# A change to a kernel

A Trainium2 kernel in raw Bass for eight cores. Each change is traced through the code before it is run; then its result is given, and at the end why.

## The inputs

From the reference program:

~~~python
kernel_name = 'mk_seq_postln_d1_jaxref_r8_9bd5e5'
_drawn_inputs = setup_inputs
def setup_inputs(seed: int=0):
    np.random.seed(seed)
    _w = jnp.asarray
    def _L0_attn_setup():
        import jax, jax.numpy as jnp
        import numpy as np
        B, S, E, H = (2, 256, 128, 16)
        D = E // H
        key = jax.random.key(seed)
        k1, k2, k3 = jax.random.split(key, 3)
        x = jax.random.normal(k1, (B, S, E), dtype=jnp.float32)
        lim_qkv = np.sqrt(6.0 / (E + 3 * E)).astype(np.float32)
        lim_out = np.sqrt(6.0 / (E + E)).astype(np.float32)
        w_qkv = jax.random.uniform(k2, (E, 3 * E), jnp.float32, -lim_qkv, lim_qkv)
        w_out = jax.random.uniform(k3, (E, E), jnp.float32, -lim_out, lim_out)
        return {'x': x, 'w_qkv': w_qkv, 'w_out': w_out}
    _L0_attn_in = _L0_attn_setup()
    def _L0_ffn_setup():
        import jax, jax.numpy as jnp
        import numpy as np
        E, H, I, K = (8, 128, 256, 2)
        B, S = (4, 256)
        key = jax.random.key(seed)
        k1, k2, k3, k4 = jax.random.split(key, 4)
        x = jax.random.normal(k1, (B, S, H), dtype=jnp.float32)
        router_w = jax.random.uniform(k2, (E, H), dtype=jnp.float32, minval=-1.0, maxval=1.0) / np.sqrt(H).astype(np.float32)
        w13 = jax.random.normal(k3, (E, H, 2 * I), dtype=jnp.float32) * 0.02
        w2 = jax.random.normal(k4, (E, I, H), dtype=jnp.float32) * 0.02
        return {'x': x, 'router_w': router_w, 'w13': w13, 'w2': w2}
    _L0_ffn_in = _L0_ffn_setup()
    _d = {'L0_attn_x': _L0_attn_in['x'], 'L0_attn_w_qkv': _L0_attn_in['w_qkv'], 'L0_attn_w_out': _L0_attn_in['w_out'], 'L0_ffn_router_w': _L0_ffn_in['router_w'], 'L0_ffn_w13': _L0_ffn_in['w13'], 'L0_ffn_w2': _L0_ffn_in['w2']}
    _x0 = _d['L0_attn_x']
    _d['L0_attn_x'] = jax.random.normal(jax.random.fold_in(jax.random.key(seed), 1), (4, 1024, 128), dtype=_x0.dtype)
    del _x0
    return _d
def setup_inputs(seed=0):
    import zlib
    import numpy as np
    out = dict(_drawn_inputs(seed))
    spreads = {}
    factors = {'L0_ffn_router_w': 8.0, 'L0_ffn_w13': 8.0, 'L0_ffn_w2': 8.0}
    for name, (base, spread) in spreads.items():
        noise = np.random.default_rng([zlib.crc32(name.encode()), seed]).standard_normal(out[name].shape)
        drawn = base * np.exp(spread * noise) if base else spread * noise
        out[name] = jnp.asarray(drawn.astype(out[name].dtype))
    for name, factor in factors.items():
        out[name] = (out[name] * factor).astype(out[name].dtype)
    return out
~~~

## The kernel

This version passes the check below.

~~~python
from contextlib import ExitStack
import concourse.bass as bass
from concourse import mybir
F32 = mybir.dt.float32
BF16 = mybir.dt.bfloat16
F32R = mybir.dt.float32r
U32 = mybir.dt.uint32
ALU = mybir.AluOpType
ACT = mybir.ActivationFunctionType
AX_X = mybir.AxisListType.X
CORES = 8
P = 128
B, S, E = 4, 1024, 128
H, D = 16, 8
OWN = B * S // CORES
BANK = 512
GROUPS = 2
G = OWN // GROUPS
GT = G // P
KEY_TILES = S // P
PAIRS = H // 2
PGS = GROUPS * PAIRS
QH = 4
QUADS = GROUPS * H // QH
KT = 2
PER_PAIR = KEY_TILES // KT
PER_QUAD = 2 * PER_PAIR
ENTRIES = PGS * PER_PAIR
SCALE = float(D) ** -0.5
EPS = 1e-5
PARTS = 2
Q_PART = [0, 0, 1]
K_PART = [0, 1, 0]
TERMS = len(Q_PART)
STRIDE = TERMS + 1
SLOT = STRIDE * D
SLOTS = P // SLOT
DEPTH = H // SLOTS
ROW_GROUPS = [(0, 1), (1, 2), (2, 4)]
AHEAD = 10
TURN_AFTER = 2
IDLE_FIRST, IDLE_STEP, IDLE_MORE = 32, 6, 3
IDLE_UNTIL = 8
IDLE_COLS = 256
UNITS = 2 * GT
LAG = 2
PBUF = 4
VCOLS = 32
NX, NI = 8, 256
TAKEN = 2
BLOCKS = NI // P
STEPS = GROUPS * NX
DLAG = 4
HBUF = 6
SILUS = 4
SLAG = 2
NORMS = 2 * GROUPS * GT
MINUS_ONES = -1.0058441162109375
def slot_of(pair):
    quad, odd = divmod(pair, 2)
    return 2 * (quad % 2), 2 * (quad // 2) + odd
def head_columns():
    head_at = {}
    for pair in range(PAIRS):
        slot, at = slot_of(pair)
        for head in range(2):
            head_at[slot + head, at] = 2 * pair + head
    return [head_at[slot, at] * D + d for half in range(0, DEPTH, 2) for slot in range(SLOTS) for d in range(D) for at in range(half, half + 2)]
def rows_of_heads():
    return [[float(row // SLOT), float(row % SLOT)] for row in range(P)]
def fill_order():
    fills = []
    for n in range(-AHEAD, ENTRIES):
        if n >= 0:
            fills.append(("scores", n))
        if n + AHEAD < ENTRIES:
            fills.append(("maxima", n + AHEAD))
    return fills
FILLS = fill_order()
FILL_OF = {fill: i for i, fill in enumerate(FILLS)}
BUFFERS = 3
def buffer_of(kind, n):
    return (FILL_OF[kind, n] + BUFFERS - 1) % BUFFERS
def fill_before(kind, n):
    i = FILL_OF[kind, n] - BUFFERS
    return FILLS[i] if i >= 0 else None
def turn_step(pg):
    return (pg + 1) * UNITS - AHEAD + TURN_AFTER
def pair_turned_at(n):
    return [pg for pg in range(PGS) if turn_step(pg) == n]
def need(engine, semaphore, count):
    if count > 0:
        engine.wait_ge(semaphore, count)
def post_ln_block(nc, head_rows, xT, xres, w_qkv, w_out, router_t, w13, w2, out):
    share_scratch = nc.dram_tensor("share_scratch", (GROUPS, NX * GT, P), F32).ap()
    with ExitStack() as ctx:
        def sb(name, shape, dt=F32):
            return ctx.enter_context(nc.sbuf_tensor(name, shape, dt))
        def bank(name, columns=BANK):
            return ctx.enter_context(nc.psum_tensor(name, [P, columns], F32))
        def sem(name):
            return ctx.enter_context(nc.semaphore(name))
        ident = sb("ident", [P, P])
        ident_r = sb("ident_r", [P, P], F32R)
        minus_half = sb("minus_half", [P, NORMS])
        expert = sb("expert", [P, NX])
        wqkv_sb = sb("wqkv_sb", [P, 3 * E])
        wout_sb = sb("wout_sb", [P, E])
        router_sb = sb("router_sb", [P, NX])
        w13_hi = sb("w13_hi", [P, NX, 2 * NI], F32R)
        w13_lo = sb("w13_lo", [P, NX, 2 * NI], F32R)
        w2_sb = sb("w2_sb", [P, NX, BLOCKS, E])
        w13_in = sb("w13_in", [P, WBUF, 2 * NI])
        zero_sb = sb("zero_sb", [P, IDLE_COLS], BF16)
        head_rows_sb = sb("head_rows_sb", [P, 2])
        QX = sb("QX", [P, DEPTH, OWN], F32R)
        KX = sb("KX", [P, DEPTH, S], F32R)
        VX = sb("VX", [P, KEY_TILES, H, VCOLS])
        probs = sb("probs", [P, PBUF, QH, G])
        maxima = sb("maxima", [P, 2, 2, 2, GT])
        row_max = sb("row_max", [P, 2, 2, GT])
        shift_sb = sb("shift_sb", [2 * GT, P], F32R)
        oT_sb = sb("oT_sb", [P, 2, P])
        inv_sum = sb("inv_sum", [P, QH, GT])
        att_sb = sb("att_sb", [P, GROUPS, GT, E])
        attT_sb = sb("attT_sb", [P, G])
        xres_sb = sb("xres_sb", [P, GROUPS, GT, E])
        res_sb = sb("res_sb", [P, GT, E])
        stats = sb("stats", [P, NORMS, 6])
        moment = sb("moment", [P, NORMS, 2])
        var = sb("var", [P, 2, NORMS])
        x1_sb = sb("x1_sb", [P, GT, E])
        x1T_sb = sb("x1T_sb", [P, G])
        x1T_hi = sb("x1T_hi", [P, GROUPS, G], F32R)
        x1T_lo = sb("x1T_lo", [P, GROUPS, G], F32R)
        ranked = sb("ranked", [P, GT, NX])
        ranked_at = sb("ranked_at", [P, GT, NX], U32)
        taken_at = sb("taken_at", [P, GT, TAKEN])
        taken = sb("taken", [P, GT, TAKEN, NX])
        prob = sb("prob", [P, GT, NX])
        weight = sb("weight", [P, 3, GT])
        taken_weight = sb("taken_weight", [P, GT, TAKEN])
        shares = sb("shares", [P, P // GT, GT])
        shares_sb = sb("shares_sb", [NX * GT, P])
        share_in = sb("share_in", [P, GROUPS, NX, G])
        out_sb = sb("out_sb", [P, GROUPS, GT, E])
        early = ExitStack()
        xT_sb = early.enter_context(nc.sbuf_tensor("xT_sb", [P, S], F32))
        q_parts = early.enter_context(nc.sbuf_tensor("q_parts", [P, PARTS, OWN], F32R))
        k_parts = early.enter_context(nc.sbuf_tensor("k_parts", [P, PARTS, S], F32R))
        early.close()
        silu_sb = sb("silu_sb", [P, SILUS, BLOCKS, G])
        hT = sb("hT", [P, HBUF, BLOCKS, G])
        yT_sb = sb("yT_sb", [P, G])
        wide = [bank(f"wide{i}", 2 * BANK) for i in range(BUFFERS)]
        psO = bank("psO")
        psM = bank("psM")
        psB = wide[0:2]
        psY = [wide[2][:, g * BANK:g * BANK + G] for g in range(GROUPS)]
        y_turned_in = [psM, psO]
        wqkv_in, x_in = [sem(f"{name}_weights_in") for name in "qkv"], [sem(f"x_in{i}") for i in range(2)]
        head_rows_in = sem("head_rows_in")
        weights_in, xres_in = sem("weights_in"), sem("xres_in")
        experts_in = [sem(f"experts_in{e}") for e in range(NX)]
        w_high, w_split = sem("w_high"), sem("w_split")
        ident_step, ident_ready, ident_rounded = sem("ident_step"), sem("ident_ready"), sem("ident_rounded")
        constants_ready, vx_ready = sem("constants_ready"), sem("vx_ready")
        zero_ready = sem("zero_ready")
        q_cleared, kx_cleared = sem("q_cleared"), sem("kx_cleared")
        projected, v_projected, v_kept = sem("projected"), sem("v_projected"), sem("v_kept")
        part_high, part_low = sem("part_high"), sem("part_low")
        k_rows_in, q_rows_in = ([sem(f"{name}_rows_in{i}") for i in range(len(ROW_GROUPS))] for name in "kq")
        keys_scored, max_done, row_max_ready = sem("keys_scored"), sem("max_done"), sem("row_max_ready")
        max_turned = sem("max_turned")
        shift_copied, shift_in = sem("shift_copied"), sem("shift_in")
        scores_ready, exp_done, pv_done = sem("scores_ready"), sem("exp_done"), sem("pv_done")
        out_copied, out_turned, normalized = sem("out_copied"), sem("out_turned"), sem("normalized")
        att_turned, attT_ready, proj_ready = sem("att_turned"), sem("attT_ready"), sem("proj_ready")
        residual_ready, var_ready, root_ready = sem("residual_ready"), sem("var_ready"), sem("root_ready")
        x1_ready, x1_turned = sem("x1_ready"), sem("x1_turned")
        x1T_ready, x1T_high, x1T_split = sem("x1T_ready"), sem("x1T_high"), sem("x1T_split")
        logits_ready, shifted_ready, ranked_ready, router_exp = sem("logits_ready"), sem("shifted_ready"), sem("ranked_ready"), sem("router_exp")
        gates_ready, shares_turned = sem("gates_ready"), sem("shares_turned")
        shares_copied, shares_stored = sem("shares_copied"), sem("shares_stored")
        shares_in = [sem(f"shares_in{g}") for g in range(GROUPS)]
        dve_step = sem("dve_step")
        gate_ready, up_ready, silu_done, up_used = sem("gate_ready"), sem("up_ready"), sem("silu_done"), sem("up_used")
        h_done = sem("h_done")
        y_ready, y_copied, y_turned = sem("y_ready"), sem("y_copied"), sem("y_turned")
        out_ready, out_stored = sem("out_ready"), sem("out_stored")
        SPLITS = [(k_parts[:, :, 0:BANK], wide[0][:, 0:BANK]), (k_parts[:, :, BANK:S], wide[0][:, BANK:2 * BANK]), (q_parts[:, :, :], psO[:, :])]
        K_SPLITS, ALL_SPLITS = 2, 3
        part_ready = [part_high, part_low]
        def lay_rows(engine, i, t, tile, parts, part, splits, laid):
            first, last = ROW_GROUPS[i]
            columns, pitch = parts.shape[2], parts.shape[1] * parts.shape[2]
            rows = tile[t:t + 1, first:first + 1, :].bitcast(F32)
            source = parts[first // 2 * (P // 2) + first % 2:, part, :].bitcast(F32)
            every = 2 // (last - first)
            engine.wait_ge(part_ready[part], splits)
            engine.dma_start(bass.AP(rows.tensor, rows.offset, [[STRIDE * DEPTH * columns, P // STRIDE], [columns, last - first], [1, columns]]),
                             bass.AP(source.tensor, source.offset, [[every * pitch, P // 2 // every], [1, columns]])).then_inc(laid[i], 16)
        def lay_q(engine, i, t):
            lay_rows(engine, i, t, QX, q_parts, Q_PART[t], ALL_SPLITS, q_rows_in)
        def lay_k(engine, i, t):
            lay_rows(engine, i, t, KX, k_parts, K_PART[t], K_SPLITS, k_rows_in)
        Q_TERMS = list(range(TERMS))
        K_TERMS = sorted(range(TERMS), key=lambda t: K_PART[t])
        block = ctx.enter_context(nc.Block())
        @block.sync
        def _(sp):
            sp.dma_start(wqkv_sb[:, E:2 * E], w_qkv[:, E:2 * E]).then_inc(wqkv_in[1], 16)
            sp.dma_start(xT_sb[:, 0:BANK], xT[:, 0:BANK]).then_inc(x_in[0], 16)
            sp.dma_start(wqkv_sb[:, 0:E], w_qkv[:, 0:E]).then_inc(wqkv_in[0], 16)
            sp.dma_start(xT_sb[:, BANK:S], xT[:, BANK:S]).then_inc(x_in[1], 16)
            sp.dma_start(wqkv_sb[:, 2 * E:3 * E], w_qkv[:, 2 * E:3 * E]).then_inc(wqkv_in[2], 16)
            sp.dma_start(head_rows_sb[:, :], head_rows).then_inc(head_rows_in, 16)
            def load_expert(e):
                sp.dma_start(w13_in[:, e % WBUF, :], w13[e]).then_inc(experts_in[e], 16)
                sp.dma_start(w2_sb[:, e, :, :], w2[e].rearrange("(k p) h -> p k h", p=P)).then_inc(experts_in[e], 16)
            for e in range(WBUF):
                load_expert(e)
            sp.wait_ge(kx_cleared, 1)
            sp.wait_ge(q_cleared, 1)
            for i in range(len(ROW_GROUPS)):
                for t in K_TERMS:
                    lay_k(sp, i, t)
                if i > 0:
                    for t in Q_TERMS:
                        lay_q(sp, i, t)
            sp.dma_start(wout_sb[:, :], w_out).then_inc(weights_in, 16)
            sp.dma_start(router_sb[:, :], router_t).then_inc(weights_in, 16)
            sp.dma_start(xres_sb[:, :, :, :], xres.rearrange("p (g t h) -> p g t h", g=GROUPS, t=GT)).then_inc(xres_in, 16)
            def load_shift(pg):
                g, pair = divmod(pg, PAIRS)
                slot, at = slot_of(pair)
                sp.wait_ge(shift_copied, pg + 1)
                row = slot * SLOT + TERMS
                first = QX[row:row + 1, at:at + 1, g * G:(g + 1) * G].bitcast(F32)
                sp.dma_start(bass.AP(first.tensor, first.offset, [[SLOT * DEPTH * OWN, 2], [P, GT], [1, P]]),
                             shift_sb[:, :].bitcast(F32)).then_inc(shift_in, 16)
            def spread_shares(g):
                sp.wait_ge(shares_copied, g + 1)
                sp.dma_start(share_scratch[g], shares_sb[:, :]).then_inc(shares_stored, 16)
                sp.wait_ge(shares_stored, (g + 1) * 16)
                for first, last in ((0, 2), (2, NX)):
                    row = share_scratch[g:g + 1, first * GT:last * GT, :].rearrange("o r p -> o (r p)")
                    sp.dma_start(share_in[:, g, first:last, :].rearrange("p e t -> p (e t)"),
                                 row.to_broadcast([P, (last - first) * G])).then_inc(shares_in[g], 16)
            for pg in range(PGS):
                load_shift(pg)
                if pg < NX - WBUF:
                    e = WBUF + pg
                    sp.wait_ge(w_split, e - WBUF + 1)
                    load_expert(e)
            for g in range(GROUPS):
                spread_shares(g)
            for g in range(GROUPS):
                sp.wait_ge(out_ready, g + 1)
                sp.dma_start(out[:, g * GT * E:(g + 1) * GT * E].rearrange("p (t h) -> p t h", t=GT),
                             out_sb[:, g, :, :]).then_inc(out_stored, 16)
            sp.wait_ge(out_stored, GROUPS * 16)
        @block.gpsimd
        def _(pool):
            nc.gpsimd.memset(KX[:, :, :].rearrange("p a t -> p (a t)").bitcast(F32), -1.0).then_inc(kx_cleared, 1)
            nc.gpsimd.memset(ident[:, :], 0.0).then_inc(ident_step, 1)
            pool.wait_ge(ident_step, 1)
            nc.gpsimd.affine_select(out=ident[:, :], in_=ident[:, :], compare_op=ALU.not_equal, fill=1.0, base=0,
                                    pattern=[[-1, P]], channel_multiplier=1).then_inc(ident_ready, 1)
            nc.gpsimd.memset(VX[:, :, :, :], 0.0).then_inc(ident_step, 1)
            pool.wait_ge(ident_step, 2)
            nc.gpsimd.memset(VX[:, :, :, D:D + 1], 1.0).then_inc(vx_ready, 1)
            pool.wait_ge(q_cleared, 1)
            for t in Q_TERMS:
                lay_q(pool, 0, t)
            nc.gpsimd.memset(minus_half[:, :], -0.5)
            for e in range(NX):
                nc.gpsimd.memset(expert[:, e:e + 1], float(e))
            nc.gpsimd.memset(shares[:, :, :], 0.0).then_inc(constants_ready, 1)
            def low_weights(e):
                pool.wait_ge(w_high, e + 1)
                nc.gpsimd.tensor_tensor(w13_lo[:, e, :], w13_in[:, e % WBUF, :], w13_hi[:, e, :].bitcast(F32), ALU.subtract).then_inc(w_split, 1)
            def root(n):
                pool.wait_ge(var_ready, n + 1)
                blocks = slice(n * GT, (n + 1) * GT)
                nc.gpsimd.tensor_tensor(var[:, 0, blocks], moment[:, blocks, 1], minus_half[:, blocks], ALU.pow).then_inc(root_ready, 1)
            def low_tokens(g):
                pool.wait_ge(x1T_high, g + 1)
                nc.gpsimd.tensor_tensor(x1T_lo[:, g, :], x1T_sb[:, :], x1T_hi[:, g, :].bitcast(F32), ALU.subtract).then_inc(x1T_split, 1)
            for e in range(NX):
                low_weights(e)
            root(0)
            low_tokens(0)
            root(1)
            low_tokens(1)
            root(2)
            root(3)
        @block.tensor
        def _(pe):
            def project(i):
                half, which = ((0, 1), (1, 1), (0, 0))[i]
                pe.wait_ge(wqkv_in[which], 16)
                pe.wait_ge(x_in[half], 16)
                nc.tensor.matmul(SPLITS[i][1], wqkv_sb[:, which * E:(which + 1) * E], xT_sb[:, half * BANK:(half + 1) * BANK],
                                 start=True, stop=True).then_inc(projected, 1)
            for i in range(len(SPLITS)):
                project(i)
            pe.wait_ge(wqkv_in[2], 16)
            for u in range(KEY_TILES):
                nc.tensor.matmul(wide[1][:, u * P:(u + 1) * P], xT_sb[:, u * P:(u + 1) * P], wqkv_sb[:, 2 * E:3 * E],
                                 start=True, stop=True).then_inc(v_projected, 1)
            def idle_products(count, target, adds=False):
                for _ in range(count):
                    nc.tensor.matmul(target, zero_sb[:, 0:P], zero_sb[:, 0:target.shape[1]], start=not adds, stop=not adds)
            def buffer_free(kind, n):
                former = fill_before(kind, n)
                if former is not None:
                    pe.wait_ge(exp_done if former[0] == "scores" else max_done, former[1] + 1)
            def score_max(m):
                pg, v = divmod(m, UNITS)
                g, pair = divmod(pg, PAIRS)
                tile, half = divmod(v, 2)
                slot, at = slot_of(pair)
                for i, (first, last) in enumerate(ROW_GROUPS):
                    if (g, v) == (0, 0) and slot == 0 and at == first:
                        pe.wait_ge(k_rows_in[i], TERMS * 16)
                        pe.wait_ge(q_rows_in[i], TERMS * 16)
                if m == 1:
                    pe.wait_ge(part_low, 2)
                if m == 2:
                    pe.wait_ge(v_kept, 2)
                buffer_free("maxima", m)
                target = wide[buffer_of("maxima", m)]
                for head in range(2):
                    rows = slice((slot + head) * SLOT, (slot + head + 1) * SLOT)
                    token = g * G + tile * P
                    last = nc.tensor.matmul(target[:, head * BANK:(head + 1) * BANK], QX[rows, at, token:token + P],
                                            KX[rows, at, half * BANK:(half + 1) * BANK], start=True, stop=True)
                last.then_inc(keys_scored, 1)
            def score(n):
                pg, j = divmod(n, PER_PAIR)
                g, pair = divmod(pg, PAIRS)
                slot, at = slot_of(pair)
                if j == 0:
                    pe.wait_ge(shift_in, (pg + 1) * 16)
                buffer_free("scores", n)
                target = wide[buffer_of("scores", n)]
                for k in range(KT):
                    keys = slice((j * KT + k) * P, (j * KT + k + 1) * P)
                    for head in range(2):
                        rows = slice((slot + head) * SLOT, (slot + head + 1) * SLOT)
                        last = nc.tensor.matmul(target[:, head * BANK + k * G:head * BANK + (k + 1) * G], KX[rows, at, keys],
                                                QX[rows, at, g * G:(g + 1) * G], start=True, stop=True)
                last.then_inc(scores_ready, 1)
            def times_v(n):
                pg, j = divmod(n, PER_PAIR)
                pair = pg % PAIRS
                pe.wait_ge(exp_done, n + 1)
                if j == 0:
                    need(pe, out_copied, pg)
                elif n < IDLE_UNTIL:
                    idle_products(IDLE_MORE, psO[:, pg % 2 * P:(pg % 2 + 1) * P], adds=True)
                for k in range(KT):
                    for head in range(2):
                        for t in range(GT):
                            at = (head * GT + t) * VCOLS
                            last = nc.tensor.matmul(psO[at:at + VCOLS, pg % 2 * P:(pg % 2 + 1) * P], VX[:, j * KT + k, 2 * pair + head, :],
                                                    probs[:, n % PBUF, head * KT + k, t * P:(t + 1) * P],
                                                    start=(j == 0 and k == 0), stop=(j == PER_PAIR - 1 and k == KT - 1))
                last.then_inc(pv_done, 1)
            misc_reader = []
            def take_misc(reader, count):
                if misc_reader:
                    pe.wait_ge(*misc_reader.pop())
                misc_reader.append((reader, count))
            def turn_max(pg):
                take_misc(shift_copied, pg + 1)
                pe.wait_ge(row_max_ready, pg + 1)
                nc.tensor.transpose(psM[0:2 * GT, 0:P], row_max[:, pg % 2].rearrange("p h t -> p (h t)"), ident[:, :]).then_inc(max_turned, 1)
            def turn_out(i):
                take_misc(normalized, i + 1)
                pe.wait_ge(out_copied, 2 * (i + 1))
                for odd in range(2):
                    last = nc.tensor.transpose(psM[:, odd * P:(odd + 1) * P], oT_sb[:, odd, :], ident[:, :])
                last.then_inc(out_turned, 1)
            def turn_att(g):
                take_misc(attT_ready, g + 1)
                pe.wait_ge(normalized, (g + 1) * QUADS // GROUPS)
                for t in range(GT):
                    last = nc.tensor.transpose(psM[:, t * P:(t + 1) * P], att_sb[:, g, t, :], ident[:, :])
                last.then_inc(att_turned, 1)
            def project_out(g):
                take_misc(residual_ready, g + 1)
                if g == 0:
                    pe.wait_ge(weights_in, 2 * 16)
                for t in range(GT):
                    last = nc.tensor.matmul(psM[:, t * P:(t + 1) * P], attT_sb[:, t * P:(t + 1) * P], wout_sb[:, :], start=True, stop=True)
                last.then_inc(proj_ready, 1)
            def turn_x1(g):
                take_misc(x1T_ready, g + 1)
                pe.wait_ge(x1_ready, g + 1)
                for t in range(GT):
                    last = nc.tensor.transpose(psM[:, t * P:(t + 1) * P], x1_sb[:, t, :], ident[:, :])
                last.then_inc(x1_turned, 1)
            def route(g):
                take_misc(ranked_ready, g + 1)
                for t in range(GT):
                    last = nc.tensor.matmul(psM[:, t * NX:(t + 1) * NX], x1T_sb[:, t * P:(t + 1) * P], router_sb[:, :], start=True, stop=True)
                last.then_inc(logits_ready, 1)
            def turn_shares(g):
                take_misc(shares_copied, g + 1)
                pe.wait_ge(gates_ready, g + 1)
                nc.tensor.transpose(psM[:, 0:P], shares[:, :, :].rearrange("p e t -> p (e t)"), ident[:, :]).then_inc(shares_turned, 1)
            def turn_y(g):
                if g == 0:
                    take_misc(out_ready, 1)
                pe.wait_ge(y_copied, g + 1)
                for t in range(GT):
                    last = nc.tensor.transpose(y_turned_in[g][:, t * P:(t + 1) * P], yT_sb[:, t * P:(t + 1) * P], ident[:, :])
                last.then_inc(y_turned, 1)
            pe.wait_ge(zero_ready, 1)
            pe.wait_ge(part_low, 3)
            idle_products(IDLE_FIRST, psO[:, 0:G])
            for n in range(-AHEAD, ENTRIES + LAG):
                if 0 <= n < ENTRIES:
                    score(n)
                if n + AHEAD < ENTRIES:
                    score_max(n + AHEAD)
                if n < LAG:
                    idle_products(IDLE_STEP, psO[:, 0:G])
                if n >= LAG:
                    times_v(n - LAG)
                for pg in pair_turned_at(n):
                    if pg == 0:
                        pe.wait_ge(ident_ready, 1)
                    turn_max(pg)
                if n > PER_QUAD and n % PER_QUAD == LAG + 1 and n < ENTRIES:
                    turn_out(n // PER_QUAD - 1)
                if n == AT_TURN:
                    turn_att(0)
                if n == AT_PROJECT:
                    project_out(0)
                if n == AT_X1:
                    turn_x1(0)
                if n == AT_ROUTE:
                    route(0)
                if n == AT_SHARES:
                    turn_shares(0)
            def three_passes(target, high, low, high_t, low_t):
                nc.tensor.matmul(target, high, high_t, start=True, stop=False)
                nc.tensor.matmul(target, high, low_t, start=False, stop=False)
                return nc.tensor.matmul(target, low, high_t, start=False, stop=True)
            def gate_or_up(f, which):
                g, e = divmod(f, NX)
                tokens = x1T_hi[:, g, :], x1T_lo[:, g, :]
                for blk in range(BLOCKS):
                    cols = slice(which * NI + blk * P, which * NI + (blk + 1) * P)
                    at = which * BANK + blk * G
                    last = three_passes(psB[f % 2][:, at:at + G], w13_hi[:, e, cols], w13_lo[:, e, cols], *tokens)
                return last
            def gate(f):
                if f % NX == 0:
                    pe.wait_ge(x1T_split, f // NX + 1)
                need(pe, silu_done, f - 1)
                gate_or_up(f, 0).then_inc(gate_ready, 1)
            def up(f):
                need(pe, up_used, f - 1)
                gate_or_up(f, 1).then_inc(up_ready, 1)
            def down(f):
                g, e = divmod(f, NX)
                y_bank = psY[g]
                if e == 0:
                    nc.tensor.matmul(y_bank, ident_r[:, :], x1T_hi[:, g, :], start=True, stop=False)
                    nc.tensor.matmul(y_bank, ident_r[:, :], x1T_lo[:, g, :], start=False, stop=False)
                pe.wait_ge(h_done, f + 1)
                for blk in range(BLOCKS):
                    last = nc.tensor.matmul(y_bank, w2_sb[:, e, blk, :], hT[:, f % HBUF, blk, :], start=False,
                                            stop=(e == NX - 1 and blk == BLOCKS - 1))
                last.then_inc(y_ready, 1)
            pe.wait_ge(exp_done, ENTRIES)
            pe.wait_ge(w_split, NX)
            pe.wait_ge(max_done, ENTRIES)
            pe.wait_ge(ident_rounded, 1)
            for f in range(STEPS + DLAG):
                if f < STEPS:
                    gate(f)
                if f == 0:
                    turn_out(QUADS - 1)
                if f == 1:
                    turn_att(1)
                if f == 5:
                    turn_x1(1)
                if f < STEPS:
                    up(f)
                if f == 6:
                    route(1)
                if f == 1:
                    project_out(1)
                if f >= DLAG:
                    down(f - DLAG)
                if f == NX:
                    turn_shares(1)
                if f == NX + 5:
                    turn_y(0)
            turn_y(1)
        @block.scalar
        def _(act):
            def high_part(i):
                parts, source = SPLITS[i]
                act.wait_ge(projected, i + 1)
                nc.scalar.copy(parts[:, 0, :], source).then_inc(part_high, 1)
            def keep_v(half):
                tiles = KEY_TILES // 2
                act.wait_ge(v_projected, (half + 1) * tiles)
                act.wait_ge(vx_ready, 1)
                nc.scalar.copy(VX[:, half * tiles:(half + 1) * tiles, :, 0:D],
                               wide[1][:, half * BANK:(half + 1) * BANK].rearrange("p (u h d) -> p u h d", u=tiles, d=D)).then_inc(v_kept, 1)
            def high_weights(e):
                act.wait_ge(experts_in[e], 2 * 16)
                nc.scalar.copy(w13_hi[:, e, :], w13_in[:, e % WBUF, :]).then_inc(w_high, 1)
            def exponentiate(n):
                act.wait_ge(scores_ready, n + 1)
                need(act, pv_done, n - PBUF + 1)
                nc.scalar.activation(probs[:, n % PBUF].rearrange("p h t -> p (h t)"), wide[buffer_of("scores", n)][:, :], ACT.Exp, scale=SCALE).then_inc(exp_done, 1)
            def copy_shift(pg):
                act.wait_ge(max_turned, pg + 1)
                need(act, shift_in, pg * 16)
                nc.scalar.copy(shift_sb[:, :], psM[0:2 * GT, 0:P]).then_inc(shift_copied, 1)
            def copy_out(pg):
                act.wait_ge(pv_done, (pg + 1) * PER_PAIR)
                need(act, out_turned, pg // 2)
                nc.scalar.copy(oT_sb[:, pg % 2, :], psO[:, pg % 2 * P:(pg % 2 + 1) * P]).then_inc(out_copied, 1)
            def copy_attT(g):
                act.wait_ge(att_turned, g + 1)
                need(act, proj_ready, g)
                nc.scalar.copy(attT_sb[:, :], psM[:, 0:G]).then_inc(attT_ready, 1)
            def copy_x1T(g):
                act.wait_ge(x1_turned, g + 1)
                need(act, logits_ready, g)
                need(act, x1T_split, g)
                nc.scalar.copy(x1T_sb[:, :], psM[:, 0:G]).then_inc(x1T_ready, 1)
                act.wait_ge(x1T_ready, g + 1)
                nc.scalar.copy(x1T_hi[:, g, :], x1T_sb[:, :]).then_inc(x1T_high, 1)
            def router_exps(g):
                act.wait_ge(shifted_ready, g + 1)
                nc.scalar.activation(prob[:, :, :], prob[:, :, :], ACT.Exp).then_inc(router_exp, 1)
            def copy_shares(g):
                act.wait_ge(shares_turned, g + 1)
                need(act, shares_stored, g * 16)
                nc.scalar.copy(shares_sb[:, :], psM[0:NX * GT, 0:P]).then_inc(shares_copied, 1)
            for i in range(len(SPLITS)):
                high_part(i)
            for half in range(2):
                keep_v(half)
            act.wait_ge(ident_ready, 1)
            nc.scalar.copy(ident_r[:, :], ident[:, :]).then_inc(ident_rounded, 1)
            for e in range(4):
                high_weights(e)
            for n in range(-AHEAD, ENTRIES):
                for pg in pair_turned_at(n - 1):
                    copy_shift(pg)
                if n >= 0:
                    exponentiate(n)
                if n % PER_PAIR == LAG - 1 and n > PER_PAIR:
                    copy_out(n // PER_PAIR - 1)
                if n % 4 == 2 and n > 0 and 4 + n // 4 < NX:
                    high_weights(4 + n // 4)
                if n == AT_TURN:
                    copy_attT(0)
                if n == AT_X1:
                    copy_x1T(0)
                if n == AT_ROUTE:
                    router_exps(0)
                if n == AT_SHARES:
                    copy_shares(0)
            copy_out(PGS - 1)
            def silu(f):
                act.wait_ge(gate_ready, f + 1)
                need(act, h_done, f - SILUS + 1)
                nc.scalar.activation(silu_sb[:, f % SILUS].rearrange("p b t -> p (b t)"), psB[f % 2][:, 0:BANK], ACT.Silu).then_inc(silu_done, 1)
            def copy_y(g):
                act.wait_ge(y_ready, (g + 1) * NX)
                need(act, y_turned, g)
                nc.scalar.copy(yT_sb[:, :], psY[g]).then_inc(y_copied, 1)
            for f in range(STEPS):
                silu(f)
                if f == 0:
                    copy_attT(1)
                if f == 5:
                    copy_x1T(1)
                if f == NX:
                    copy_shares(1)
                if f == 7:
                    router_exps(1)
                if f == NX + 4:
                    copy_y(0)
            copy_y(1)
        @block.vector
        def _(dve):
            nc.vector.memset(QX[:, :, :].rearrange("p a t -> p (a t)").bitcast(F32), 0.0).then_inc(q_cleared, 1)
            nc.vector.memset(zero_sb[:, :], 0.0).then_inc(zero_ready, 1)
            def low_part(i):
                parts, source = SPLITS[i]
                dve.wait_ge(part_high, i + 1)
                nc.vector.tensor_tensor(parts[:, 1, :], source, parts[:, 0, :].bitcast(F32), ALU.subtract).then_inc(part_low, 1)
            for i in range(len(SPLITS)):
                low_part(i)
            def find_max(m):
                pg, v = divmod(m, UNITS)
                tile, half = divmod(v, 2)
                dve.wait_ge(keys_scored, m + 1)
                nc.vector.tensor_reduce(maxima[:, pg % 2, half, :, tile], wide[buffer_of("maxima", m)][:, :].rearrange("p (h k) -> p h k", h=2),
                                        AX_X, ALU.max).then_inc(max_done, 1)
            def join_max(pg):
                dve.wait_ge(max_done, (pg + 1) * UNITS)
                need(dve, max_turned, pg - 1)
                nc.vector.tensor_tensor(row_max[:, pg % 2], maxima[:, pg % 2, 0], maxima[:, pg % 2, 1], ALU.max).then_inc(row_max_ready, 1)
            made = [0]
            def step(instruction):
                instruction.then_inc(dve_step, 1)
                made[0] += 1
            def settle():
                dve.wait_ge(dve_step, made[0])
            def link(instruction):
                step(instruction)
                settle()
            def normalize(i):
                g, quad = divmod(i, QUADS // GROUPS)
                turned = psM[:, 0:G].rearrange("p (h t c) -> p h t c", t=GT, c=VCOLS)
                dve.wait_ge(out_turned, i + 1)
                link(nc.vector.reciprocal(inv_sum[:, :, :], turned[:, :, :, D]))
                heads = att_sb[:, g, :, quad * QH * D:(quad + 1) * QH * D].rearrange("p t (h d) -> p h t d", d=D)
                nc.vector.tensor_tensor(heads, turned[:, :, :, 0:D], inv_sum[:, :, :].unsqueeze(3).to_broadcast([P, QH, GT, D]),
                                        ALU.mult).then_inc(normalized, 1)
            def statistics(n, src, t):
                step(nc.vector.bn_stats(stats[:, n * GT + t, :], src[:, t, :]))
            def moments(n):
                settle()
                for block in range(n * GT, (n + 1) * GT):
                    last = nc.vector.bn_aggr(moment[:, block, :], stats[:, block, :])
                step(last)
            def add_eps(n):
                settle()
                variances = moment[:, n * GT:(n + 1) * GT, 1]
                nc.vector.tensor_scalar(variances, variances, EPS, None, ALU.add).then_inc(var_ready, 1)
            def inverse_root(n):
                blocks = slice(n * GT, (n + 1) * GT)
                dve.wait_ge(root_ready, n + 1)
                inverse, factor = (var[:, m, blocks] for m in range(2))
                link(nc.vector.tensor_tensor(factor, inverse, inverse, ALU.mult))
                link(nc.vector.tensor_tensor(factor, factor, moment[:, blocks, 1], ALU.mult))
                link(nc.vector.tensor_scalar(factor, factor, -0.5, 1.5, ALU.mult, ALU.add))
                link(nc.vector.tensor_tensor(inverse, inverse, factor, ALU.mult))
            def residual(g):
                dve.wait_ge(proj_ready, g + 1)
                if g == 0:
                    dve.wait_ge(xres_in, 16)
                nc.vector.tensor_tensor(res_sb[:, :, :], psM[:, 0:G].rearrange("p (t h) -> p t h", t=GT), xres_sb[:, g], ALU.add).then_inc(residual_ready, 1)
            def residual_statistics(g, t):
                dve.wait_ge(residual_ready, g + 1)
                statistics(g, res_sb, t)
            def norm1(g):
                need(dve, x1_turned, g)
                for t in range(GT):
                    n = g * GT + t
                    last = nc.vector.tensor_scalar(x1_sb[:, t, :], res_sb[:, t, :], moment[:, n, 0:1], var[:, 0, n:n + 1],
                                                   ALU.subtract, ALU.mult)
                last.then_inc(x1_ready, 1)
            def rank_logits(g):
                dve.wait_ge(logits_ready, g + 1)
                for t in range(GT):
                    last = nc.vector.max(ranked[:, t, :], psM[:, t * NX:(t + 1) * NX])
                link(last)
                nc.vector.tensor_tensor(prob[:, :, :], ranked[:, :, :], ranked[:, :, 0:1].to_broadcast([P, GT, NX]),
                                        ALU.subtract).then_inc(shifted_ready, 1)
                for t in range(GT):
                    last = nc.vector.max_index(ranked_at[:, t, :], ranked[:, t, :], psM[:, t * NX:(t + 1) * NX])
                last.then_inc(ranked_ready, 1)
            def mark_taken(g):
                if g == 0:
                    dve.wait_ge(constants_ready, 1)
                dve.wait_ge(ranked_ready, g + 1)
                link(nc.vector.tensor_copy(taken_at[:, :, :], ranked_at[:, :, 0:TAKEN]))
                for t in range(GT):
                    last = nc.vector.tensor_tensor(taken[:, t], taken_at[:, t, :].unsqueeze(2).to_broadcast([P, TAKEN, NX]),
                                                   expert[:, :].unsqueeze(1).to_broadcast([P, TAKEN, NX]), ALU.is_equal)
                step(last)
            def share(g):
                dve.wait_ge(router_exp, g + 1)
                total, pair, inverse = (weight[:, k] for k in range(3))
                nc.vector.tensor_tensor(pair, prob[:, :, 0], prob[:, :, 1], ALU.add)
                link(nc.vector.tensor_reduce(total, prob[:, :, :], AX_X, ALU.add))
                link(nc.vector.scalar_tensor_tensor(out=pair, in0=total, scalar=1e-6, in1=pair, op0=ALU.mult, op1=ALU.add))
                link(nc.vector.reciprocal(inverse, pair))
                link(nc.vector.tensor_tensor(taken_weight[:, :, :], prob[:, :, 0:TAKEN], inverse.unsqueeze(2).to_broadcast([P, GT, TAKEN]), ALU.mult))
                for t in range(GT):
                    last = nc.vector.tensor_tensor(taken[:, t], taken[:, t], taken_weight[:, t, :].unsqueeze(2).to_broadcast([P, TAKEN, NX]), ALU.mult)
                link(last)
                need(dve, shares_turned, g)
                nc.vector.tensor_tensor(shares[:, 0:NX, :].rearrange("p e t -> p t e"), taken[:, :, 0, :], taken[:, :, 1, :],
                                        ALU.add).then_inc(gates_ready, 1)
            for n in range(-AHEAD, ENTRIES):
                m = n + AHEAD
                if m < ENTRIES:
                    find_max(m)
                    if m % UNITS == UNITS - 1:
                        join_max(m // UNITS)
                if n > PER_QUAD and n % PER_QUAD == LAG + 1:
                    normalize(n // PER_QUAD - 1)
                if n == AT_PROJECT:
                    residual(0)
                for t in range(GT):
                    if n == AT_PROJECT + 1 + t:
                        residual_statistics(0, t)
                if n == AT_PROJECT + 1 + GT:
                    moments(0)
                if n == AT_PROJECT + 2 + GT:
                    add_eps(0)
                if n == AT_X1 - 2:
                    inverse_root(0)
                    norm1(0)
                if n == AT_ROUTE:
                    rank_logits(0)
                    mark_taken(0)
                    share(0)
            def up_times(f):
                dve.wait_ge(silu_done, f + 1)
                dve.wait_ge(up_ready, f + 1)
                silu = silu_sb[:, f % SILUS]
                nc.vector.tensor_tensor(silu, psB[f % 2][:, BANK:2 * BANK].rearrange("p (b t) -> p b t", b=BLOCKS), silu, ALU.mult).then_inc(up_used, 1)
            def share_times(f):
                g, e = divmod(f, NX)
                if e == 0:
                    dve.wait_ge(shares_in[g], 2 * 16)
                dve.wait_ge(up_used, f + 1)
                need(dve, y_ready, f - HBUF + 1)
                nc.vector.tensor_tensor(hT[:, f % HBUF], silu_sb[:, f % SILUS], share_in[:, g, e, :].unsqueeze(1).to_broadcast([P, BLOCKS, G]),
                                        ALU.mult).then_inc(h_done, 1)
            def norm2(g):
                dve.wait_ge(y_turned, g + 1)
                sums = y_turned_in[g][:, 0:G].rearrange("p (t h) -> p t h", t=GT)
                for t in range(GT):
                    n = (GROUPS + g) * GT + t
                    last = nc.vector.tensor_scalar(out_sb[:, g, t, :], sums[:, t, :], moment[:, n, 0:1], var[:, 0, n:n + 1],
                                                   ALU.subtract, ALU.mult)
                last.then_inc(out_ready, 1)
            def statistics2(g):
                dve.wait_ge(y_turned, g + 1)
                for t in range(GT):
                    statistics(GROUPS + g, y_turned_in[g][:, 0:G].rearrange("p (t h) -> p t h", t=GT), t)
                moments(GROUPS + g)
                add_eps(GROUPS + g)
            normalize(QUADS - 1)
            for f in range(STEPS):
                up_times(f)
                if f == 1:
                    residual(1)
                    for t in range(GT):
                        residual_statistics(1, t)
                    moments(1)
                    add_eps(1)
                if f == 3:
                    inverse_root(1)
                    norm1(1)
                if f == 6:
                    rank_logits(1)
                    mark_taken(1)
                if f == 7:
                    share(1)
                if f >= SLAG:
                    share_times(f - SLAG)
                if f == NX + 5:
                    statistics2(0)
            for f in range(STEPS - SLAG, STEPS):
                share_times(f)
            inverse_root(2)
            norm2(0)
            statistics2(1)
            inverse_root(3)
            norm2(1)
WBUF = 4
AT_TURN = ENTRIES // GROUPS + 13
AT_PROJECT = AT_TURN + 2
AT_X1 = ENTRIES - AHEAD + 3
AT_ROUTE = AT_X1 + 1
AT_SHARES = AT_X1 + 4
def kernel(L0_attn_x, L0_attn_w_qkv, L0_attn_w_out, L0_ffn_router_w, L0_ffn_w13, L0_ffn_w2):
    import numpy as np
    import concourse.bacc as bacc
    from concourse.bass_utils import run_bass_kernel_spmd
    x = np.asarray(L0_attn_x)
    w_qkv = np.asarray(L0_attn_w_qkv)
    order = np.asarray(head_columns())
    shared = {
        "head_rows": np.asarray(rows_of_heads(), dtype=np.float32),
        "w_qkv": np.ascontiguousarray(np.concatenate([w_qkv[:, order], w_qkv[:, E + order], w_qkv[:, 2 * E:]], axis=1)),
        "w_out": np.ascontiguousarray(L0_attn_w_out),
        "router_t": np.ascontiguousarray(np.asarray(L0_ffn_router_w).T),
        "w13": np.ascontiguousarray(L0_ffn_w13),
        "w2": np.ascontiguousarray(L0_ffn_w2),
    }
    in_maps = []
    for core in range(CORES):
        b, s = divmod(core, CORES // B)
        halves = x[b].reshape(CORES // B, OWN, E)
        own, other = halves[s], halves[1 - s]
        in_maps.append({
            "xT": np.ascontiguousarray(np.concatenate([own, other]).T),
            "xres": np.ascontiguousarray(own.reshape(GROUPS * GT, P, E).transpose(1, 0, 2).reshape(P, GROUPS * GT * E)),
            **shared,
        })
    names = ["head_rows", "xT", "xres", "w_qkv", "w_out", "router_t", "w13", "w2"]
    nc = bacc.Bacc("TRN2", target_bir_lowering=False, num_devices=CORES)
    args = [nc.dram_tensor(n, in_maps[0][n].shape, mybir.dt.from_np(in_maps[0][n].dtype), kind="ExternalInput").ap() for n in names]
    out = nc.dram_tensor("out", (P, GROUPS * GT * E), F32, kind="ExternalOutput").ap()
    post_ln_block(nc, *args, out)
    results = run_bass_kernel_spmd(nc, in_maps, core_ids=list(range(CORES))).results
    got = np.stack([results[core]["out"] for core in range(CORES)])
    return got.reshape(B, CORES // B, P, GROUPS * GT, E).transpose(0, 1, 3, 2, 4).reshape(B, S, E)
~~~

## The check

Each version is built for the chip and then run in the instruction-level simulator with its race detector on. The run must end, and the outputs must be finite and agree with the reference within bounds. A version can fail by a data race, a semaphore race, a deadlock, NaN or inf, wrong values, a read of memory that it has not written, or a refusal by the build. The simulator fills memory that was never written with NaN and refuses most reads of bytes that still belong to an earlier tile. The race detector takes semaphore waits and drains, with what follows from them, as order. Queue order serves between TensorE's matmuls and transposes, except in the row-tile case below; on another engine it does not order a compute instruction's write after an earlier compute instruction's read, whatever the distance. It also counts as data races, when nothing orders them, two engines on one PSUM bank and 32-partition quadrant, reads included; two matmuls from different row tiles of one tiling mode into one bank and quadrant; and two Pool instructions in which different Q7 cores both read or both write the same 16 partitions, the cores being counted from each operand's start partition. A wait on an engine's compute instruction covers its earlier compute instructions. Most reads of SBUF or PSUM bytes last written under another tensor's name are refused, padding included.

## Change 1, to the kernel above

~~~diff
--- before.py
+++ after.py
@@ -37,8 +37,8 @@
 SLOTS = P // SLOT
 DEPTH = H // SLOTS
 ROW_GROUPS = [(0, 1), (1, 2), (2, 4)]
-AHEAD = 10
-TURN_AFTER = 2
+AHEAD = 8
+TURN_AFTER = 1
 IDLE_FIRST, IDLE_STEP, IDLE_MORE = 32, 6, 3
 IDLE_UNTIL = 8
 IDLE_COLS = 256
@@ -118,8 +118,7 @@
         VX = sb("VX", [P, KEY_TILES, H, VCOLS])
         probs = sb("probs", [P, PBUF, QH, G])
         maxima = sb("maxima", [P, 2, 2, 2, GT])
-        row_max = sb("row_max", [P, 2, 2, GT])
-        shift_sb = sb("shift_sb", [2 * GT, P], F32R)
+        row_max = sb("row_max", [P, 2, GT, 2 * SLOT])
         oT_sb = sb("oT_sb", [P, 2, P])
         inv_sum = sb("inv_sum", [P, QH, GT])
         att_sb = sb("att_sb", [P, GROUPS, GT, E])
@@ -172,7 +171,7 @@
         k_rows_in, q_rows_in = ([sem(f"{name}_rows_in{i}") for i in range(len(ROW_GROUPS))] for name in "kq")
         keys_scored, max_done, row_max_ready = sem("keys_scored"), sem("max_done"), sem("row_max_ready")
         max_turned = sem("max_turned")
-        shift_copied, shift_in = sem("shift_copied"), sem("shift_in")
+        row_max_cleared, shift_laid = sem("row_max_cleared"), sem("shift_laid")
         scores_ready, exp_done, pv_done = sem("scores_ready"), sem("exp_done"), sem("pv_done")
         out_copied, out_turned, normalized = sem("out_copied"), sem("out_turned"), sem("normalized")
         att_turned, attT_ready, proj_ready = sem("att_turned"), sem("attT_ready"), sem("proj_ready")
@@ -194,7 +193,7 @@
         def lay_rows(engine, i, t, tile, parts, part, splits, laid):
             first, last = ROW_GROUPS[i]
             columns, pitch = parts.shape[2], parts.shape[1] * parts.shape[2]
-            rows = tile[t:t + 1, first:first + 1, :].bitcast(F32)
+            rows = tile[t + 1:t + 2, first:first + 1, :].bitcast(F32)
             source = parts[first // 2 * (P // 2) + first % 2:, part, :].bitcast(F32)
             every = 2 // (last - first)
             engine.wait_ge(part_ready[part], splits)
@@ -231,14 +230,6 @@
             sp.dma_start(wout_sb[:, :], w_out).then_inc(weights_in, 16)
             sp.dma_start(router_sb[:, :], router_t).then_inc(weights_in, 16)
             sp.dma_start(xres_sb[:, :, :, :], xres.rearrange("p (g t h) -> p g t h", g=GROUPS, t=GT)).then_inc(xres_in, 16)
-            def load_shift(pg):
-                g, pair = divmod(pg, PAIRS)
-                slot, at = slot_of(pair)
-                sp.wait_ge(shift_copied, pg + 1)
-                row = slot * SLOT + TERMS
-                first = QX[row:row + 1, at:at + 1, g * G:(g + 1) * G].bitcast(F32)
-                sp.dma_start(bass.AP(first.tensor, first.offset, [[SLOT * DEPTH * OWN, 2], [P, GT], [1, P]]),
-                             shift_sb[:, :].bitcast(F32)).then_inc(shift_in, 16)
             def spread_shares(g):
                 sp.wait_ge(shares_copied, g + 1)
                 sp.dma_start(share_scratch[g], shares_sb[:, :]).then_inc(shares_stored, 16)
@@ -248,7 +239,6 @@
                     sp.dma_start(share_in[:, g, first:last, :].rearrange("p e t -> p (e t)"),
                                  row.to_broadcast([P, (last - first) * G])).then_inc(shares_in[g], 16)
             for pg in range(PGS):
-                load_shift(pg)
                 if pg < NX - WBUF:
                     e = WBUF + pg
                     sp.wait_ge(w_split, e - WBUF + 1)
@@ -264,6 +254,7 @@
         def _(pool):
             nc.gpsimd.memset(KX[:, :, :].rearrange("p a t -> p (a t)").bitcast(F32), -1.0).then_inc(kx_cleared, 1)
             nc.gpsimd.memset(ident[:, :], 0.0).then_inc(ident_step, 1)
+            nc.gpsimd.memset(row_max[:, :, :, :], 0.0).then_inc(row_max_cleared, 1)
             pool.wait_ge(ident_step, 1)
             nc.gpsimd.affine_select(out=ident[:, :], in_=ident[:, :], compare_op=ALU.not_equal, fill=1.0, base=0,
                                     pattern=[[-1, P]], channel_multiplier=1).then_inc(ident_ready, 1)
@@ -342,7 +333,7 @@
                 g, pair = divmod(pg, PAIRS)
                 slot, at = slot_of(pair)
                 if j == 0:
-                    pe.wait_ge(shift_in, (pg + 1) * 16)
+                    pe.wait_ge(shift_laid, 2 * (pg + 1))
                 buffer_free("scores", n)
                 target = wide[buffer_of("scores", n)]
                 for k in range(KT):
@@ -374,9 +365,11 @@
                     pe.wait_ge(*misc_reader.pop())
                 misc_reader.append((reader, count))
             def turn_max(pg):
-                take_misc(shift_copied, pg + 1)
+                take_misc(shift_laid, 2 * (pg + 1))
                 pe.wait_ge(row_max_ready, pg + 1)
-                nc.tensor.transpose(psM[0:2 * GT, 0:P], row_max[:, pg % 2].rearrange("p h t -> p (h t)"), ident[:, :]).then_inc(max_turned, 1)
+                for t in range(GT):
+                    last = nc.tensor.transpose(psM[0:SLOT + 1, t * P:(t + 1) * P], row_max[:, pg % 2, t, 0:SLOT + 1], ident[:, :])
+                last.then_inc(max_turned, 1)
             def turn_out(i):
                 take_misc(normalized, i + 1)
                 pe.wait_ge(out_copied, 2 * (i + 1))
@@ -523,9 +516,12 @@
                 need(act, pv_done, n - PBUF + 1)
                 nc.scalar.activation(probs[:, n % PBUF].rearrange("p h t -> p (h t)"), wide[buffer_of("scores", n)][:, :], ACT.Exp, scale=SCALE).then_inc(exp_done, 1)
             def copy_shift(pg):
+                g, pair = divmod(pg, PAIRS)
+                slot, at = slot_of(pair)
                 act.wait_ge(max_turned, pg + 1)
-                need(act, shift_in, pg * 16)
-                nc.scalar.copy(shift_sb[:, :], psM[0:2 * GT, 0:P]).then_inc(shift_copied, 1)
+                for head in range(2):
+                    row = (slot + head) * SLOT
+                    nc.scalar.copy(QX[row:row + 1, at, g * G:(g + 1) * G], psM[head * SLOT:head * SLOT + 1, 0:G]).then_inc(shift_laid, 1)
             def copy_out(pg):
                 act.wait_ge(pv_done, (pg + 1) * PER_PAIR)
                 need(act, out_turned, pg // 2)
@@ -614,7 +610,10 @@
             def join_max(pg):
                 dve.wait_ge(max_done, (pg + 1) * UNITS)
                 need(dve, max_turned, pg - 1)
-                nc.vector.tensor_tensor(row_max[:, pg % 2], maxima[:, pg % 2, 0], maxima[:, pg % 2, 1], ALU.max).then_inc(row_max_ready, 1)
+                if pg == 0:
+                    dve.wait_ge(row_max_cleared, 1)
+                heads = row_max[:, pg % 2].rearrange("p t (h r) -> p h t r", r=SLOT)
+                nc.vector.tensor_tensor(heads[:, :, :, 0], maxima[:, pg % 2, 0], maxima[:, pg % 2, 1], ALU.max).then_inc(row_max_ready, 1)
             made = [0]
             def step(instruction):
                 instruction.then_inc(dve_step, 1)
@@ -779,7 +778,7 @@
             inverse_root(3)
             norm2(1)
 WBUF = 4
-AT_TURN = ENTRIES // GROUPS + 13
+AT_TURN = ENTRIES // GROUPS + 14
 AT_PROJECT = AT_TURN + 2
 AT_X1 = ENTRIES - AHEAD + 3
 AT_ROUTE = AT_X1 + 1
~~~

### Trace

1. The diff, in order.
 - AHEAD 10→8 and TURN_AFTER 2→1: FILLS, buffer_of, turn_step and the AT_ steps.
 - row_max becomes [P, 2, GT, 64]; shift_sb goes.
 - Semaphores shift_copied/shift_in become row_max_cleared/shift_laid.
 - lay_rows starts at row t+1.
 - load_shift and its call go.
 - Pool clears row_max.
 - score waits on shift_laid.
 - turn_max makes GT transposes into psM[0:33].
 - copy_shift makes two copies from psM rows 0 and 32 into QX.
 - join_max writes strided columns.
 - AT_TURN is +14.

2. Constants: GT=2, G=256, UNITS=4, PER_PAIR=4, ENTRIES=64, PGS=16, QUADS=8, SLOT=32, DEPTH=4. turn_step(pg) = 4(pg+1)-8+1 = 4pg-3. AT_TURN=46, AT_PROJECT=48, AT_X1=59, AT_ROUTE=60, AT_SHARES=63.

3. Row layout. Terms t=0..2 land on partitions t+1+4i, i=0..31, so 1 to 127: in bounds. KX keeps -1.0 on rows 0, 4, 8…, and QX keeps 0.0 there except the shift at row (slot+head)*32. Each score gets -1·shift exactly once. Q and K move together, so the term products are unchanged. The shift row is the slot's row 0, where row 3 was before.

4. New operands. `nc.scalar.copy(QX[row:row + 1, at, ...], psM[head * SLOT:head * SLOT + 1, 0:G])`: output rows are 0, 32, 64 or 96 and input rows are 0 or 32, all quadrant starts. Both shapes are [1, 256]. ScalarE may read PSUM and write SBUF, and the F32R output rounds as shift_sb did. Each transpose takes [128, 33] into [33, 128] of fp32, at columns 0:128 and 128:256 of one bank; the second clears only bits, and data stays, as the Trainium skill's PSUM page states of first_mm. Rows 0 and 32 are both written before ScalarE reads them.

5. Are columns 1 to 31 of row_max ever unwritten? The memset covers the whole tile, both halves. join_max(0) has `dve.wait_ge(row_max_cleared, 1)`, and turn_max waits row_max_ready, so PE inherits that order. The write view is "p t (h r) -> p h t r" at r=0, [P,2,GT], the shape of maxima[:, pg % 2, 0]; head 0 is column 0 and head 1 is column 32. The inserted Pool memset leaves ident_step's counts at 1 and 2, and every operand starts at partition 0, so the core split agrees.

6. Does ScalarE's QX write race with the clear, the DMAs or earlier reads? The DVE memset precedes join_max on DVE; row_max_ready, then max_turned, carry it to ScalarE. The lay_q DMAs write partitions 1, 2, 3 mod 4, other bytes. score_max(pg) reads precede turn_max(pg) on PE, so max_turned covers them. Other pairs' score_max calls read a different (slot, at), or a different g column range for the same pair in group 1. score(4pg) waits `2 * (pg + 1)`, which is both copies. No overlap is left unordered.

7. row_max reuse: join_max(pg) needs max_turned pg-1, the turn of pg-2, incremented on the last transpose; MATMULs complete in program order. For psM, the next user waits shift_laid 2(pg+1) through take_misc, so both copies have finished before PE writes the bank again.

8. maxima reuse with less lead is the sharp question: find_max of pg+2 writes maxima[pg % 2], which join_max(pg) read on DVE, and queue order does not cover that. Its first trip is m=4pg+8, at PE step n=4pg. There score(4pg) is issued first with its wait on shift_laid 2(pg+1). That implies copy_shift(pg), max_turned(pg), row_max_ready(pg), hence join_max(pg) complete. keys_scored for m carries this to DVE. At pg=0, m=8 comes at n=0 after score(0); at pg=13, m=60 comes at n=52 after score(52). The order holds.

9. Wide buffers. First fills are maxima 0, 1, 2 in buffers 2, 0, 1, so the m==1 and m==2 waits still guard wide[0] and wide[1]. scores 0 is fill 8, buffer 1, reusing maxima 5. In the middle, maxima(n+8) follows scores(n-1) and scores(n) follows maxima(n+6); buffer_free derives both from FILLS. At the end scores 63 reuses scores 60. The feed-forward part still waits exp_done 64 and max_done 64.

10. Can the turn cycle deadlock? pg=0: maxima 0..3 at n=-8..-5, join at -5, turn at -3, ScalarE copies at its n=-2, score(0) at 0. pg=7: join at 23, turn at 25, copy at 26, score at 28. pg=15: join at 55, turn at 57, copy at 58, score at 60. ScalarE's copy_shift(pg) precedes exponentiate(4pg-2), and PE's turn at 4pg-3 needs only exponentials up to 4pg-5. It closes.

11. psM schedule. turn_out falls at 11, 19, …, 59; turn_max at 1 mod 4. At 46 turn_att waits copy_shift(12), which ScalarE does at 46 before copy_attT(0); normalize(3) ended at DVE step 35. project_out at 48 is followed by turn_max(13) at 49, waiting residual(0), which DVE does at 48. Statistics take 49, 50, moments 51, eps 52, norm1 at 57.

12. Does step 59 collide, since turn_out(6) and turn_x1(0) share it? PE issues turn_out(6) first; it needs out_copied 14, and copy_out(13) is at ScalarE step 57, after times_v(55). turn_x1 then waits normalized 7, which DVE supplies at 59, after norm1 at 57. ScalarE's copy_x1T(0) sits after exponentiate(59), whose score was issued already. Steps 60 and 63 follow: route, rank_logits, router_exps, share, turn_shares, copy_shares, each after what it waits for, all below 64.

13. Removed block. load_shift's waits go with its DMA; the load_expert loop keeps `sp.wait_ge(w_split, ...)`, which guards w13_in. SP now blocks less. Semaphore count is unchanged. SBUF grows by 480 B net, with a rough total near 180 KiB against about 208 KiB usable.

14. Idle products start at n=-8 into psO after part_low 3, and end at n=1 before times_v(0) at n=2; no new reader of psO appears.

15. Nothing found breaks order, layout or range. The riskiest access is find_max's rewrite of maxima at lead 8, closed by `pe.wait_ge(shift_laid, 2 * (pg + 1))` in score before score_max; second is ScalarE's one-row QX write, legal at quadrant starts. The forecast is a pass.

Verdict before the run: it passes the check (chance of passing: 90 in 100).

### Result

The version passed the check. It also gave the right result on a Trainium2 chip.

## Why change 1 passed

A near version deadlocked:

~~~text
DeadlockException: Deadlock detected!
simulate(): machine quiescent with 16 timeline(s) still parked — deadlock:
  Core 0: ACT waits for PE, PE waits for ACT.
  Core 0: ACT is stuck at I-2091 (TensorCopy, kernel.py:532): att_turned (Sem
~~~

From that version to this one:

~~~diff
--- before.py
+++ after.py
@@ -779,5 +779,5 @@
             norm2(1)
 WBUF = 4
-AT_TURN = ENTRIES // GROUPS + 13
+AT_TURN = ENTRIES // GROUPS + 14
 AT_PROJECT = AT_TURN + 2
 AT_X1 = ENTRIES - AHEAD + 3
~~~

The change could most easily have broken in the order in which PE and ScalarE meet `psM`. `turn_step(pg)` is now 4·pg−3, so PE issues `turn_max(12)` at n=45. `turn_att(0)` is the next user, and its `take_misc` waits for `shift_laid` 26. That count comes from `copy_shift(12)`, which ScalarE runs at n=46, from `pair_turned_at(n - 1)`, ahead of `if n == AT_TURN: copy_attT(0)`.

`AT_TURN = ENTRIES // GROUPS + 14` gives 46, so ScalarE copies the shift first and then waits for `att_turned`.

The near version has +13, which gives 45. PE then reaches `turn_att(0)` at n=45 and waits for `shift_laid` 26, while ScalarE at n=45 enters `copy_attT(0)` and waits for `att_turned`, before its n=46 copy. The message names this: ACT stuck on `att_turned`, PE and ACT waiting on each other.

In the first kernel 45 was safe, because `turn_step` was 4·pg−4: `turn_max(12)` came at 44 and its copy at the head of ScalarE's step 45. The rule comes from the code's in-order waits: `AT_TURN` must not fall on a `turn_max` step, since ScalarE makes that turn's copy only one step later.

The trace in hindsight. The forecast was right, and step 11 decided it: "ScalarE does at 46 before copy_attT(0)" is the line that the near version loses.

- Step 10, "needs only exponentials up to 4pg-5": for pg 1 to 14 the maxima fill 4pg+5 waits for exponential 4pg-4. It still precedes ScalarE's copy.
- Step 13, "a rough total near 180 KiB": the printed tiles do sum to about 178 KiB, but `early.close()` frees the three early tiles' 16 KiB for `silu_sb` and `hT`, so at most about 162 KiB is held at once.
- Step 14, "and end at n=1": `IDLE_MORE` products run in `times_v` 1, 2, 3, 5, 6 and 7, the last at n=9. They add zeros.

The final step ranks the `maxima` reuse as riskiest; its order recounts as stated. The run settles the doubts about one-row copies into `QX` and about the `psM` order.

To carry over. When a lead or a turn offset in an interleaved schedule moves, recompute for each hand-set step, such as `AT_TURN`, whether the other engine's copy of the previous tenant of the shared bank comes before its wait on the next one.
